# A change to a kernel

A Trainium2 kernel in raw Bass. Each change is traced through the code before it is run; then its result is given, and at the end why.

## The inputs

From the reference program:

~~~python
kernel_name = 'mk_prb_d1_jaxref_r4_b363d1'
_drawn_inputs = setup_inputs
def setup_inputs(seed: int=0):
    np.random.seed(seed)
    _w = jnp.asarray
    def _L0_attn_setup():
        import jax, jax.numpy as jnp
        import numpy as np
        BSZ, L, D, N = (2, 512, 256, 16)
        key = jax.random.key(seed)
        ks = jax.random.split(key, 6)
        x = jax.random.normal(ks[0], (BSZ, L, D), dtype=jnp.float32)
        A = -0.5 - 0.5 * jax.random.uniform(ks[1], (D, N), dtype=jnp.float32)
        s = 1.0 / np.sqrt(D)
        W_delta = jax.random.normal(ks[2], (D, D), dtype=jnp.float32) * s
        delta_bias = jnp.zeros((D,), dtype=jnp.float32)
        W_B = jax.random.normal(ks[3], (D * N, D), dtype=jnp.float32) * s
        W_C = jax.random.normal(ks[4], (D * N, D), dtype=jnp.float32) * s
        return {'x': x, 'A': A, 'W_delta': W_delta, 'delta_bias': delta_bias, 'W_B': W_B, 'W_C': W_C}
    _L0_attn_in = _L0_attn_setup()
    def _L0_ffn_setup():
        import jax, jax.numpy as jnp
        import numpy as np
        E = 8
        K = 2
        D = 256
        P = 1024
        key = jax.random.key(seed)
        ks = jax.random.split(key, 8)
        s = lambda fan_in: 1.0 / np.sqrt(fan_in)
        x = jax.random.normal(ks[0], (2, 512, D), dtype=jnp.float32)
        W1 = jax.random.normal(ks[1], (E, D, P), dtype=jnp.float32) * s(D)
        b1 = jax.random.normal(ks[2], (E, P), dtype=jnp.float32) * 0.01
        W2 = jax.random.normal(ks[3], (E, P, D), dtype=jnp.float32) * s(P)
        b2 = jax.random.normal(ks[4], (E, D), dtype=jnp.float32) * 0.01
        Wr = jax.random.normal(ks[5], (D, E), dtype=jnp.float32) * s(D)
        br = jax.random.normal(ks[6], (E,), dtype=jnp.float32) * 0.01
        return {'x': x, 'W1': W1, 'b1': b1, 'W2': W2, 'b2': b2, 'Wr': Wr, 'br': br}
    _L0_ffn_in = _L0_ffn_setup()
    _d = {'L0_attn_x': _L0_attn_in['x'], 'L0_attn_A': _L0_attn_in['A'], 'L0_attn_W_delta': _L0_attn_in['W_delta'], 'L0_attn_delta_bias': _L0_attn_in['delta_bias'], 'L0_attn_W_B': _L0_attn_in['W_B'], 'L0_attn_W_C': _L0_attn_in['W_C'], 'L0_ffn_W1': _L0_ffn_in['W1'], 'L0_ffn_b1': _L0_ffn_in['b1'], 'L0_ffn_W2': _L0_ffn_in['W2'], 'L0_ffn_b2': _L0_ffn_in['b2'], 'L0_ffn_Wr': _L0_ffn_in['Wr'], 'L0_ffn_br': _L0_ffn_in['br']}
    _x0 = _d['L0_attn_x']
    _d['L0_attn_x'] = jax.random.normal(jax.random.fold_in(jax.random.key(seed), 1), (2, 2048, 256), dtype=_x0.dtype)
    del _x0
    return _d
def setup_inputs(seed=0):
    import zlib
    import numpy as np
    out = dict(_drawn_inputs(seed))
    spreads = {'L0_attn_delta_bias': (0.0, 0.1)}
    factors = {'L0_ffn_b1': 38.052, 'L0_ffn_b2': 25.632, 'L0_ffn_br': 5.714}
    for name, (base, spread) in spreads.items():
        noise = np.random.default_rng([zlib.crc32(name.encode()), seed]).standard_normal(out[name].shape)
        drawn = base * np.exp(spread * noise) if base else spread * noise
        out[name] = jnp.asarray(drawn.astype(out[name].dtype))
    for name, factor in factors.items():
        out[name] = (out[name] * factor).astype(out[name].dtype)
    return out
~~~

## The kernel

This version passes the check below. Parts that the changes do not touch are left out, as marked.

~~~python
from contextlib import ExitStack
import concourse.bass as bass
import concourse.mybir as mybir
from concourse.alu_op_type import AluOpType as ALU
F32 = mybir.dt.float32
F16 = mybir.dt.float16
I32 = mybir.dt.int32
U32 = mybir.dt.uint32
ACT = mybir.ActivationFunctionType
AX = mybir.AxisListType
P = 128
B, L, D = 2, 2048, 256
T = B * L
N = 16
E = 8
F = 1024
KC = D // P
FC = F // P
NT = T // P
CH = 512
CT = CH // P
NCH = T // CH
RCH = L // CH
EPS = 1e-5
WSCALE = 64.0
BT = 256
BS = BT // P
PAIRB, SINGB = 31, 9
NBLK = PAIRB + SINGB
MAXB = T // BT
BIG = 3.0e38
TILES = KC * N
PIECE = 1024
NPIECE = 4
META = 2
NS = 2 * PAIRB + SINGB + 1
ROUND = float(3 << 22)
HOLE = T // 2
class Chain:
    def __init__(self, eng, sem):
        self.eng, self.sem, self.n = eng, sem, 0
    def run(self, ins):
        self.n += 1
        ins.then_inc(self.sem, 1)
        self.eng.wait_ge(self.sem, self.n)
TILE_N = NCH * TILES
SPLITS = E * NPIECE
E0, STEP, STEP1 = 0, 7, 3
PAIRS = FC // 2
W_BUF, HL_BUF = 3, 2
GN = 2
GW = GN * D
NG = N // GN
DEFER = 3
AHEAD = 2
READY = 2
def pair(b):
    return b < PAIRB
def block_start(b):
    return E0 + STEP * min(b, PAIRB) + STEP1 * max(b - PAIRB, 0)
def rows_of(b):
    return BS if pair(b) else 1
def column(b):
    return BS * min(b, PAIRB) + max(b - PAIRB, 0)
def halves(b):
    return 2 if pair(b) else 1
def halves_before(b):
    return 2 * min(b, PAIRB) + max(b - PAIRB, 0)
def h_banks_before(b):
    return PAIRS * min(b, PAIRB) + 2 * max(b - PAIRB, 0)
def gathers(b):
    return sum(rows_of(k) for k in range(b % 2, b + 1, 2))
def down_steps(b):
    return list(range(block_start(b + 1) + halves(b + 1), block_start(b + 2)))
def down_part(b, k):
    all_of = [(s, fc) for s in range(rows_of(b)) for fc in range(FC)]
    n = len(down_steps(b))
    return all_of[k * len(all_of) // n:(k + 1) * len(all_of) // n]
E_END = block_start(NBLK)
SUMMED_APART = range(E_END, TILE_N - 1)
SUM_LAG = 3
HIDDEN_AT = {block_start(b) + q: (b, q) for b in range(NBLK) for q in range(halves(b))}
DOWN_AT = {g: (b, k) for b in range(NBLK) for k, g in enumerate(down_steps(b))}
DOWN_END = {down_steps(b)[-1]: b for b in range(NBLK)}
TURN_AT = {block_start(b) - 2: b for b in range(1, NBLK)}
TAKE_Y_AT = {g + 1: b for g, b in DOWN_END.items()}
TAKE_Y_AT_OF = {b: g for g, b in TAKE_Y_AT.items()}
def quiet(g):
    near = (-1, 0, 1) if g < block_start(PAIRB) - 3 else (0,)
    while any(g + k in TURN_AT for k in near):
        g += 1
    return g
Z_AT = {quiet(c * TILES + 13 + 15 * hf): (c + 1, hf) for c in range(NCH - 1) for hf in range(KC)}
ROW_AT = {quiet(c * TILES + 21 + 16 * hf): (c, hf) for c in range(NCH) for hf in range(KC) if (c, hf) < (NCH - 1, 1)}
ROW_AT_OF = {v: g for g, v in ROW_AT.items()}
def turn_bank_uses():
    order = [("turn", 0)]
    for g in range(TILE_N):
        if g in ROW_AT:
            order.append(("row",) + ROW_AT[g])
        if g in Z_AT:
            order.append(("z",) + Z_AT[g])
        if g in TURN_AT:
            order.append(("turn", TURN_AT[g]))
    return {name: i for i, name in enumerate(order)}
def tile_banks(always, spare):
    last, bank, before = {}, [], []
    for g in range(TILE_N):
        allowed = always + ([spare] if g >= E_END else [])
        pick = min(allowed, key=lambda k: last.get(k, -1))
        bank.append(pick)
        before.append(last.get(pick))
        last[pick] = g
    return bank, before
def piece_step(k):
    first = {2: 0, 3: 3, 4: 12, 5: 18, 6: 19, 7: 25, 8: 33, 9: 39, 10: 40, 11: 47}
    return first[k] if k in first else 54 + 21 * ((k - 12) // 4) + (0, 6, 7, 14)[k % 4]
def low_lag(j):
    return 3 if j == 0 else 2 if j < 8 else 4
PARTS = [("P", 2, 1), ("P", 3, 3), ("B", 5, 4), ("C", 5, 5), ("B", 6, 6), ("C", 6, 7), ("B", 7, 10), ("C", 7, 11)]
PARTS += [("P", k, piece_step(k)) for k in range(4, SPLITS)]
LOW_BY_VECTOR = (2, 3, 5)
PART_STEP = {}
for _j, (_kind, _k, _g) in enumerate(PARTS):
    PART_STEP.setdefault(_g, []).append(_j)
LOW_STEP, STORE_STEP = {}, {}
for _j, (_kind, _k, _g) in enumerate(PARTS):
    LOW_STEP.setdefault(_g + low_lag(_j), []).append(_j)
    STORE_STEP.setdefault(_g + low_lag(_j) + 1, []).append(_j)
GROUP_PART = {(_kind, _k): _j for _j, (_kind, _k, _g) in enumerate(PARTS) if _kind != "P"}
def first_block(place):
    return -(-28 * place // E)
FIRST_BLOCK = {first_block(place): place for place in range(E)}
def add_step(b, s):
    g = TAKE_Y_AT_OF[b]
    return g + 3 + (s if b < PAIRB - 2 else 0)
def row_step(c, hf):
    g = ROW_AT_OF[c, hf] + 5
    while g < block_start(PAIRB) and g % STEP in (2, 3, 4):
        g += 1
    return g
def yo_part(b):
    return 0 if pair(b) else (b - PAIRB) % BS
def pieces_before(place, last_part):
    n = place * NPIECE + last_part + 1
    return [(n + HL_BUF - 1 - r) // HL_BUF for r in range(HL_BUF)]
ROW_ADD_AT = {row_step(c, hf): (c, hf) for c in range(NCH - 1) for hf in range(KC)}
def adds_before():
    count, n = {}, 0
    for g in range(TILE_N + 8):
        if g in ROW_ADD_AT:
            count[("row",) + ROW_ADD_AT[g]] = n
            n += 1
        for b in range(NBLK):
            for s in range(rows_of(b)):
                if add_step(b, s) == g:
                    count["block", b, s] = n
                    n += 1
    return count, n
def wait_low(eng, keep, j):
    if j in LOW_BY_VECTOR:
        eng.wait_ge(keep["p_low_v"], LOW_BY_VECTOR.index(j) + 1)
    else:
        eng.wait_ge(keep["p_lo"], sum(1 for k in range(j + 1) if k not in LOW_BY_VECTOR))
def load_part(sp, io, keep, j):
    kind, k, _ = PARTS[j]
    r, wst = j % W_BUF, keep["wst"]
    if kind == "P":
        place, pc = k // NPIECE, k % NPIECE
        ex = bass.ds(sp.value_load(keep["order"][0:1, place:place + 1], min_val=0, max_val=E - 1), 1)
    if j >= W_BUF:
        wait_low(sp, keep, j - W_BUF)
    if kind != "P":
        src = io["WBT" if kind == "B" else "WCT"].rearrange("(c p) m -> p c m", p=P)
        sp.dma_start(wst[:, r, :].rearrange("p (c f) -> p c f", c=KC),
                     src[:, :, k * GW:(k + 1) * GW]).then_inc(keep["piece_in"][r], 16)
    elif pc < KC:
        sp.dma_start(wst[:, r, :], io["W1"][ex, pc * P:(pc + 1) * P, :].rearrange("a p f -> (a p) f"))\
            .then_inc(keep["piece_in"][r], 16)
    else:
        fc = (pc - KC) * (FC // 2)
        sp.dma_start(wst[:, r, :].rearrange("p (c d) -> p c d", d=D),
                     io["W2"][ex, fc * P:(fc + FC // 2) * P, :].rearrange("a (c p) d -> p (a c) d", p=P))\
            .then_inc(keep["piece_in"][r], 16)
def store_part(sp, io, keep, j):
    kind, k, _ = PARTS[j]
    if kind == "P":
        wait_low(sp, keep, j)
        sp.dma_start(io["wsplit"][k // NPIECE, :, k % NPIECE, :, :].rearrange("p h f -> p (h f)"),
                     keep["whl"][:, k % HL_BUF].rearrange("p h f -> p (h f)")).then_inc(keep["piece_out"][k % HL_BUF], 16)
def part_target(keep, j, part):
    kind, k, _ = PARTS[j]
    if kind == "P":
        return keep["whl"][:, k % HL_BUF, part, :].rearrange("p (c f) -> p c f", c=KC)
    W = keep["WB" if kind == "B" else "WC"][:].rearrange("p h c n d -> p h c (n d)")
    return W[:, part, :, k * GW:(k + 1) * GW]
def part_source(keep, j):
    return keep["wst"][:, j % W_BUF, :].rearrange("p (c f) -> p c f", c=KC)
def scale_part(nc, act, keep, j):
    act.wait_ge(keep["piece_in"][j % W_BUF], (j // W_BUF + 1) * 16)
    if j not in LOW_BY_VECTOR:
        nc.scalar.activation(part_source(keep, j), part_source(keep, j), ACT.Copy,
                             scale=WSCALE).then_inc(keep["p_scaled"], 1)
def high_part(nc, act, keep, j):
    kind, k, _ = PARTS[j]
    if kind == "P":
        act.wait_ge(keep["piece_out"][k % HL_BUF], k // HL_BUF * 16)
    if j in LOW_BY_VECTOR:
        nc.scalar.activation(part_target(keep, j, 0), part_source(keep, j), ACT.Copy,
                             scale=WSCALE).then_inc(keep["p_hi"], 1)
        return
    act.wait_ge(keep["p_scaled"], sum(1 for m in range(j + 1) if m not in LOW_BY_VECTOR))
    nc.scalar.activation(part_target(keep, j, 0), part_source(keep, j), ACT.Copy).then_inc(keep["p_hi"], 1)
def low_part(nc, eng, keep, j):
    eng.wait_ge(keep["p_hi"], j + 1)
    if j in LOW_BY_VECTOR:
        nc.vector.scalar_tensor_tensor(part_target(keep, j, 1), part_source(keep, j), WSCALE, part_target(keep, j, 0),
                                       ALU.mult, ALU.subtract).then_inc(keep["p_low_v"], 1)
    else:
        nc.gpsimd.tensor_tensor(part_target(keep, j, 1), part_source(keep, j), part_target(keep, j, 0),
                                ALU.subtract).then_inc(keep["p_lo"], 1)
def place_of(eng, keep, b):
    return bass.ds(eng.value_load(keep["eblk"][0:1, b:b + 1], min_val=0, max_val=E - 1), 1)
def expert_of(eng, keep, b):
    return bass.ds(eng.value_load(keep["eid"][0:1, b:b + 1], min_val=0, max_val=E - 1), 1)
ROW_PARTS = 4
ROW_STORES = ROW_PARTS
def gather(nc, io, keep, b):
    for s in range(rows_of(b)):
        at = column(b) + s
        nc.gpsimd.indirect_dma_start(
            out=keep["xb"][:, b % 2, s], out_offset=None, in_=io["xrows"],
            in_offset=bass.IndirectOffsetOnAxis(keep["row"][:, at:at + 1], 0)).then_inc(keep["xb_in"][b % 2], 16)
def w1_tile(keep):
    return keep["x"][:].rearrange("p t d -> p (t d)")[:, 0:2048].bitcast(F16).rearrange(
        "p (c h f) -> p c h f", c=KC, h=2)
def load_first_w1(sp, io, keep):
    ex = bass.ds(sp.value_load(keep["order"][0:1, 0:1], min_val=0, max_val=E - 1), 1)
    for r in range(AHEAD):
        sp.wait_ge(keep["piece_out"][r], 16)
    sp.dma_start(w1_tile(keep), io["wsplit"][0:1, :, 0:KC].rearrange("a p c h f -> p (a c) h f"))\
        .then_inc(keep["w1_in"], 16)
    sp.dma_start(keep["b1"][:, 0], io["b1"][ex].rearrange("a p c -> p (a c)")).then_inc(keep["w1_in"], 16)
def load_w1(sp, io, keep, b):
    place, ex = place_of(sp, keep, b), expert_of(sp, keep, b)
    if b in FIRST_BLOCK:
        for r, n in enumerate(pieces_before(FIRST_BLOCK[b], KC - 1)):
            sp.wait_ge(keep["piece_out"][r], n * 16)
    sp.dma_start(w1_tile(keep), io["wsplit"][place, :, 0:KC].rearrange("a p c h f -> p (a c) h f"))\
        .then_inc(keep["w1_in"], 16)
    sp.dma_start(keep["b1"][:, b % 2], io["b1"][ex].rearrange("a p c -> p (a c)")).then_inc(keep["w1_in"], 16)
def prologue(nc, io, keep, banks, ctx, sems):
    def sb(name, shape, dt):
        return ctx.enter_context(nc.sbuf_tensor(name, shape, dt))
    def sem(name):
        return sems.enter_context(nc.semaphore(name))
    XP, SLOTS = 4, 5
    ITEMS = [("B", 0), ("C", 0), ("B", 1), ("C", 1), ("B", 2), ("C", 2), ("B", 3), ("C", 3),
             ("P", 0), ("P", 1), ("B", 4), ("C", 4)]
    BY_VECTOR = (10,)
    ORDER_ITEM = 8
    BY_ACT = 6
    EARLY = SLOTS + W_BUF
# ... lines 264 to 272 left out
    rev, thr = sb("rev", [P, E], F32), sb("thr", [P, MAXB], F32)
    blk = sb("blk", [P, PAIRB + 1], F32)[:, 0:PAIRB]
    zero = sb("zero", [1, D + META], F32)
    tid, trash = sb("tid", [P, NT], F32), sb("trash", [P, BS], F32)
# ... lines 277 to 285 left out
    top, rowc = sb("top", [P, NT], F32), sb("rowc", [P, E], F16)
    posf, slotf = sb("posf", [P, NBLK], F32), sb("slotf", [P, 2, NT], F32)
    found1, hole = sb("found1", [P, NS], F32), sb("hole", [P, NS], F32)
    hot_hi = keep["wst"][:].rearrange("p r f -> p (r f)").bitcast(F16)[:, 0:2 * NT * NS].rearrange(
# ... lines 290 to 301 left out
    gap_ps, exp_ps, dw_ps = (banks[6][:, k * NT:(k + 1) * NT] for k in range(3))
    after_ps = banks[6][:, 96:96 + NBLK * E].rearrange("p (b e) -> p b e", e=E)
    posf_ps = banks[6][:, 416:416 + NBLK]
    counts, table = banks[7][:, P:P + 2 * E], banks[7][:, 2 * P:2 * P + 2 * NS]
    table = table.rearrange("p (k s) -> p k s", k=2)
# ... lines 307 to 329 left out
    def split_part(i, part):
        kind, k = ITEMS[i]
        if kind == "P":
            return keep["whl"][:, k, part].rearrange("p (c f) -> p c f", c=KC)
        return dst[kind][:, part, :, k * GW:(k + 1) * GW]
    def by_pool(i):
        return sum(1 for k in range(i + 1) if k not in BY_VECTOR)
    def low_made(eng, i):
        if i in BY_VECTOR:
            eng.wait_ge(i_low_v, BY_VECTOR.index(i) + 1)
        else:
            eng.wait_ge(i_lo, by_pool(i))
    def stage(i):
        if SLOTS <= i < EARLY:
            return keep["wst"][:, i - SLOTS, :].rearrange("p (c f) -> p c f", c=KC)
        return st_of[i % EARLY]
    def turned(c, kc):
        return banks[c % 2 * KC + kc]
    def low_of_group(eng, kind, k):
        low_made(eng, ITEMS.index((kind, k)))
    def last_pieces_split(eng):
        low_made(eng, ORDER_ITEM + AHEAD - 1)
    def low_by_pool(i):
        nc.gpsimd.wait_ge(i_hi, i + 1)
        nc.gpsimd.tensor_tensor(split_part(i, 1), stage(i), split_part(i, 0), ALU.subtract).then_inc(i_lo, 1)
    def low_by_vector(i):
        nc.vector.wait_ge(i_hi, i + 1)
        nc.vector.scalar_tensor_tensor(split_part(i, 1), stage(i), WSCALE, split_part(i, 0),
                                       ALU.mult, ALU.subtract).then_inc(i_low_v, 1)
    def pro_sync(sp):
        def load_item(i):
            kind, k = ITEMS[i]
            if i >= EARLY:
                low_made(sp, i - EARLY)
            if kind == "P":
                ex = bass.ds(sp.value_load(keep["order"][0:1, 0:1], min_val=0, max_val=E - 1), 1)
                sp.dma_start(stage(i).rearrange("p c f -> p (c f)"),
                             io["W1"][ex, k * P:(k + 1) * P, :].rearrange("a p f -> (a p) f"))\
                    .then_inc(item_in[i % EARLY], 16)
            else:
                sp.dma_start(stage(i), src[kind][:, :, k * GW:(k + 1) * GW]).then_inc(item_in[i % EARLY], 16)
# ... lines 371 to 396 left out
    def pro_pool(pool):
# ... lines 398 to 408 left out
        nc.gpsimd.iota(thr[:], pattern=[[BT, MAXB]], base=P, channel_multiplier=0,
                       allow_small_or_imprecise_dtypes=True)
        nc.gpsimd.iota(blk[:], pattern=[[1, PAIRB]], base=0, channel_multiplier=0,
                       allow_small_or_imprecise_dtypes=True)
        nc.gpsimd.iota(lane[:], pattern=[[1, P]], base=0, channel_multiplier=0,
# ... lines 414 to 431 left out
    def pro_act(act):
        def high(i):
            act.wait_ge(item_in[i % EARLY], (i // EARLY + 1) * 16)
            if i in BY_VECTOR:
                nc.scalar.activation(split_part(i, 0), stage(i), ACT.Copy, scale=WSCALE).then_inc(i_hi, 1)
                return
            nc.scalar.activation(stage(i), stage(i), ACT.Copy, scale=WSCALE).then_inc(i_scaled, 1)
            act.wait_ge(i_scaled, by_pool(i))
            nc.scalar.activation(split_part(i, 0), stage(i), ACT.Copy).then_inc(i_hi, 1)
        def turned_high(c, kc):
            act.wait_ge(xt_ready, c * KC + kc + 1)
            nc.scalar.activation(xT[:, c, 0, kc, :], turned(c, kc)[:], ACT.Copy).then_inc(xt_hi[kc], 1)
# ... lines 444 to 449 left out
        def normalise(c):
            for q in range(CT):
                t = c * CT + q
                ins = nc.scalar.activation(xall[:, t, 0:D], xall[:, t, 0:D], ACT.Identity, scale=rstd[:, t:t + 1],
                                           bias=shift[:, t:t + 1])
            ins.then_inc(xn_act, 1)
        def high_turned(c):
            for kc in range(KC):
                turned_high(c, kc)
        def store_rows(k):
            first = k * NT // ROW_PARTS
            at = first * P + (HOLE <= first * P)
            nc.scalar.dma_start(io["xrows"][at:at + NT // ROW_PARTS * P, :].rearrange("(i p) d -> p i d", p=P),
                                xall[:, first:first + NT // ROW_PARTS, :])\
                .then_inc(keep["rows_out" if k else "row0_out"], 16)
        act.wait_ge(var_ready, 1)
# ... lines 466 to 511 left out
        def statistics(k):
            dve.wait_ge(x_in[k], 16)
            for i in range(k * NT // XP, (k + 1) * NT // XP):
                v.bn_stats(stats[:, i, :], xall[:, i, 0:D]).then_inc(stat_chain, 1)
            ch.n += NT // XP
# ... lines 517 to 529 left out
        def scale(h):
            half = slice(h * NT // 2, (h + 1) * NT // 2)
            sd, rh = std[:, half], rstd[:, half]
            dve.wait_ge(std_ready, h + 1)
            ch.run(v.reciprocal(rh, sd))
            ch.run(v.tensor_tensor(sd, rh, rh, ALU.mult))
            ch.run(v.tensor_tensor(sd, sd, var[:, half], ALU.mult))
            ch.run(v.tensor_scalar(sd, sd, -0.5, 1.5, ALU.mult, ALU.add))
            ch.run(v.tensor_tensor(rh, rh, sd, ALU.mult))
            ch.run(v.scalar_tensor_tensor(shift[:, half], mean[:, half], -1.0, rh, ALU.mult, ALU.mult))
            dve.sem_inc(norm_ready, 1)
        def normalise(c):
            for q in range(CT):
                t = c * CT + q
                ins = v.tensor_scalar(xall[:, t, 0:D], xall[:, t, 0:D], mean[:, t:t + 1], rstd[:, t:t + 1],
                                      ALU.subtract, ALU.mult)
            ins.then_inc(xn_vec, 1)
        def low_turned(c):
            for kc in range(KC):
                dve.wait_ge(xt_hi[kc], c + 1)
                v.tensor_tensor(xT[:, c, 1, kc, :], turned(c, kc)[:], xT[:, c, 0, kc, :],
                                ALU.subtract).then_inc(xt_lo[kc], 1)
# ... lines 552 to 574 left out
        def per_token(ap):
            return ap.unsqueeze(2).broadcast_to([P, NT, E])
        def per_expert(ap):
            return ap.unsqueeze(1).broadcast_to([P, NT, E])
        def across(ap):
            return ap.unsqueeze(1).broadcast_to([P, E, E])
        def along(ap):
            return ap.unsqueeze(2).broadcast_to([P, E, E])
        def all_rows(ap):
            return ap.unsqueeze(2).broadcast_to([P, E, NT])
# ... lines 585 to 665 left out
        def past(ap, n):
            return ap.unsqueeze(1).broadcast_to([P, n, E])
        def of_block(ap, n):
            return ap.unsqueeze(2).broadcast_to([P, n, E])
# ... lines 670 to 694 left out
    def pro_pe(pe):
        mm = nc.tensor.matmul
        def turn(c):
            if c < BY_ACT:
                pe.wait_ge(xn_act, c + 1)
            else:
                pe.wait_ge(xn_vec, c - BY_ACT + 1)
            for kc in range(KC):
                if c >= 2:
                    pe.wait_ge(xt_lo[kc], c - 1)
                for q in range(CT):
                    ins = nc.tensor.transpose(turned(c, kc)[:, q * P:(q + 1) * P],
                                              xall[:, c * CT + q, kc * P:(kc + 1) * P], ident[:])
                ins.then_inc(xt_ready, 1)
        def score(c):
            for done in xt_lo:
                pe.wait_ge(done, c + 1)
            for q in range(CT):
                at = (c * CT + q) * 2 * E
                n = 0
                for kc in range(KC):
                    for a in range(2):
                        n += 1
                        ins = mm(banks[6][:, at:at + 2 * E].rearrange("p (b e) -> p b e", b=2),
                                 xT[:, c, a, kc, q * P:(q + 1) * P], Wr[:, :, kc, :],
                                 start=(n == 1), stop=(n == 2 * KC))
            ins.then_inc(sc_ready, 1)
        def project_z():
            for done in xt_lo:
                pe.wait_ge(done, NCH - 1)
            for hf in range(KC):
                k = 0
                for kc in range(KC):
                    for a, b in ((0, 0), (0, 1), (1, 0)):
                        k += 1
                        ins = mm(banks[hf][:], Wd[:, a, kc, hf * P:(hf + 1) * P], xT[:, 0, b, kc, :],
                                 start=(k == 1), stop=(k == 3 * KC))
            ins.then_inc(z_ready, 1)
# ... lines 733 to 756 left out
        for k in range(2):
            pe.wait_ge(hi_named, k + 1)
            for i in range(NT):
                h, at = divmod(i, NT // 2)
                if at == 0:
                    pe.wait_ge(lo_made, k * 2 + h + 1)
                ins = mm(table[:, k], hot_lo[:, (k * 2 + h) % 3, at], hot_hi[:, k, i],
                         start=(i == 0), stop=(i == NT - 1))
                if (k, i) == (0, NT // 2 - 1):
# ... lines 766 to 772 left out
def scan_and_experts(nc, io, keep, banks, ctx, sems, first):
    def sb(name, shape, dt):
        return ctx.enter_context(nc.sbuf_tensor(name, shape, dt))
    def sem(name):
        return sems.enter_context(nc.semaphore(name))
    AR, MR, HR = 5, 4, 3
    LEAD = AR - 1
# ... lines 780 to 840 left out
    USE = turn_bank_uses()
    ADD, ADDS = adds_before()
    acc_half = [io["acc"][h * (HOLE + 1):h * (HOLE + 1) + HOLE, :] for h in range(2)]
    acc_tok = [half.rearrange("(i p) d -> p i d", p=P) for half in acc_half]
    LAST_ROWS = slice((NCH - 1) * CT, NCH * CT)
    LAST_HALF = slice((NCH // 2 - 1) * CT, NCH // 2 * CT)
    def tile(g):
        return g // TILES, g % TILES // N, g % N
    def products(g):
        return g + 1 - (g // N + 1)
    def chunk_rows(c, hf):
        at = c % (NCH // 2) * CT
        return acc_tok[c // (NCH // 2)][:, at:at + CT, hf * P:(hf + 1) * P]
    def loop_sync(sp):
        def load_w2(b):
            place = place_of(sp, keep, b)
            if b >= 1:
                sp.wait_ge(y_made, b)
            if b in FIRST_BLOCK:
                for r, n in enumerate(pieces_before(FIRST_BLOCK[b], NPIECE - 1)):
                    sp.wait_ge(keep["piece_out"][r], n * 16)
            sp.dma_start(w2.rearrange("p c h f d -> p c h (f d)"),
                         io["wsplit"][place, :, KC:NPIECE].rearrange("a p c h f -> p (a c) h f"))\
                .then_inc(w2_in, 16)
        def load_b2(b):
            ex = expert_of(sp, keep, b)
            if b >= 1:
                sp.wait_ge(y_taken, b)
            sp.dma_start(b2[:], io["b2"][ex, :].broadcast_to([P, D])).then_inc(b2_in, 16)
        def load_next_w1(b):
            sp.wait_ge(H_done, h_banks_before(b))
            if b >= 2:
                sp.wait_ge(gelu_done, (b - 1) * FC)
            load_w1(sp, io, keep, b)
        sp.wait_ge(first["blocks_set"], 1)
        for g in range(TILE_N):
            for j in STORE_STEP.get(g, ()):
# ... lines 878 to 880 left out
            if g == 8:
                for half in range(2):
                    sp.dma_start(acc_half[half], io["x"][half]).then_inc(acc_set, 16)
            b, q = HIDDEN_AT.get(g - 1, (NBLK, 0))
            if b + 1 < NBLK and q == halves(b) - 1:
                load_next_w1(b + 1)
            b = DOWN_END.get(g - 1, NBLK)
            if b + 1 < NBLK:
                load_w2(b + 1)
            if g == 7:
                load_w2(0)
                load_b2(0)
            b = TAKE_Y_AT.get(g - 2, NBLK)
            if b + 1 < NBLK:
                load_b2(b + 1)
        sp.wait_ge(added, ADDS * 16)
# ... lines 897 to 903 left out
    def loop_act(act):
        def exp_tile(g):
            c, hf, n = tile(g)
            if n == 0 and c >= 1:
                act.wait_ge(delta_done, (c - 1) * KC + hf + 1)
            if g >= AR:
                act.wait_ge(h_done, g - AR + 1)
            nc.scalar.activation(aexp[:, g % AR], dcur[:, hf, :], ACT.Exp,
                                 scale=A[:, hf, n:n + 1]).then_inc(a_ready, 1)
        def less_one(g):
            act.wait_ge(a_ready, g + 1)
            if g >= MR:
                act.wait_ge(ux_done, g - MR + 1)
            nc.scalar.activation(ax[:, g % MR], aexp[:, g % AR], ACT.Copy, bias=-1.0).then_inc(em1_done, 1)
        def save_state(g):
            act.wait_ge(h_done, g + 1)
            s = g % TILES
            nc.scalar.activation(state[:, s:s + 1], hb[:, g % HR, CH - 1:CH], ACT.Copy).then_inc(state_saved, 1)
        def take_z(c, hf):
            part = (c - 1) * KC + hf
            if part >= 1:
                act.wait_ge(delta_done, part)
            act.wait_ge(turn_made, USE["z", c, hf] + 1)
            bias = keep["dbias"][:, hf:hf + 1]
            nc.scalar.activation(zt[:], Tps[:], ACT.Abs, scale=1.0 / WSCALE, bias=bias).then_inc(z_chain, 1)
            nc.scalar.activation(dcur[:, hf], Tps[:], ACT.Relu, scale=1.0 / WSCALE, bias=bias).then_inc(turn_taken, 1)
            act.wait_ge(z_chain, part * 2 + 1)
            nc.scalar.activation(zt[:], zt[:], ACT.Exp, scale=-1.0).then_inc(z_chain, 1)
            act.wait_ge(z_chain, part * 2 + 2)
            nc.scalar.activation(zt[:], zt[:], ACT.Ln, bias=1.0).then_inc(ln_done, 1)
        def rows_at(b):
            return slice(0, rows_of(b) * P)
        def gelus(b, q):
            act.wait_ge(w1_in, (b + 1) * 32)
            if b >= 1:
                act.wait_ge(lo_done, halves_before(b - 1) + q + 1 if pair(b) else halves_before(b))
            per_bank = 2 if pair(b) else 4
            n = FC // halves(b)
            for fc in range(q * n, (q + 1) * n):
                at = fc % per_bank * (512 // per_bank)
                if fc % per_bank == 0:
                    act.wait_ge(H_done, h_banks_before(b) + fc // per_bank + 1)
                nc.scalar.activation(h32[:, fc, rows_at(b)], Hps[fc // per_bank % 2][:, at:at + rows_of(b) * P],
                                     ACT.Gelu_apprx_tanh, bias=b1[:, b % 2, fc:fc + 1],
                                     scale=1.0 / WSCALE).then_inc(gelu_done, 1)
        def high_h(b, q):
            n = FC // halves(b)
            act.wait_ge(gelu_done, b * FC + (q + 1) * n)
            if b >= 2:
                act.wait_ge(y_made, b - 1)
            fs = slice(q * n, (q + 1) * n)
            nc.scalar.activation(hs[b % 2][0][:, fs, rows_at(b)], h32[:, fs, rows_at(b)], ACT.Copy).then_inc(hi_done, 1)
        act.wait_ge(first["delta_ready"], 1)
        first["last_pieces_split"](act)
        for g in range(LEAD):
            exp_tile(g)
            if g == 0:
                less_one(g)
        act.wait_ge(first["table_made"], 1)
        for g in range(1, MR - 1):
            less_one(g)
        for g in range(TILE_N):
            b, q = HIDDEN_AT.get(g - 1, (None, None))
            last = b is not None and q == halves(b) - 1
            if b is not None:
                gelus(b, q)
                high_h(b, q)
                if last and g - 1 + LEAD < TILE_N and halves(b) == 2:
                    exp_tile(g - 1 + LEAD)
            for j in PART_STEP.get(g, ()):
                scale_part(nc, act, keep, j)
            if g >= 1 and (g - 1) // TILES % RCH != RCH - 1:
                save_state(g - 1)
            if g - 1 in Z_AT:
                take_z(*Z_AT[g - 1])
            if (b is None or last) and g + LEAD < TILE_N:
                exp_tile(g + LEAD)
            if g + MR - 1 < TILE_N:
# ... lines 982 to 984 left out
    def loop_pool(pool):
        def restore_x(c, hf):
            before = c * TILES + hf * N
            if before:
                pool.wait_ge(ax_done, before)
            nc.gpsimd.tensor_tensor(x32[:], xT[:, c, 0, hf], xT[:, c, 1, hf], ALU.add).then_inc(x32_done, 1)
        def times_x(g):
            c, hf, n = tile(g)
            pool.wait_ge(em1_done, g + 1)
            if n == 0:
                pool.wait_ge(x32_done, c * KC + hf + 1)
            nc.gpsimd.tensor_tensor(ax[:, g % MR], ax[:, g % MR], x32[:], ALU.mult).then_inc(ax_done, 1)
        def sum_apart(g):
            hf = g % TILES // N
            pool.wait_ge(hc_done, products(g))
            pool.wait_ge(c_taken, g)
            nc.gpsimd.tensor_tensor(ysum[:, hf], ysum[:, hf], part_y[:, g % 4], ALU.add).then_inc(c_taken, 1)
        def add_delta(c, hf):
            pool.wait_ge(ln_done, (c - 1) * KC + hf + 1)
            nc.gpsimd.tensor_tensor(dcur[:, hf], dcur[:, hf], zt[:], ALU.add).then_inc(delta_done, 1)
        def gather_next(b):
            if b >= 2:
                pool.wait_ge(turn_made, USE["turn", b - 2] + 1)
                pool.wait_ge(w_set, b - 1)
            gather(nc, io, keep, b)
        def low_h(b, q):
            n = FC // halves(b)
            fs, rs = slice(q * n, (q + 1) * n), slice(0, rows_of(b) * P)
            pool.wait_ge(hi_done, halves_before(b) + q + 1)
            nc.gpsimd.tensor_tensor(hs[b % 2][1][:, fs, rs], h32[:, fs, rs], hs[b % 2][0][:, fs, rs],
                                    ALU.subtract).then_inc(lo_done, 1)
        def slot_data(b):
            n, at = rows_of(b), column(b)
            if b == 0:
                pool.wait_ge(first["target_set"], 1)
            w0, dw = (xb[:, b % 2, 0:n, D + m] for m in range(META))
            tt = nc.gpsimd.tensor_tensor
            pool.wait_ge(xb_in[b % 2], gathers(b) * 16)
            if b >= 1:
                pool.wait_ge(w_set, b)
            if b >= 4:
                pool.wait_ge(y_weighted, b - 3)
            tt(w_moved[:, 0:n], keep["second"][:, at:at + n], dw, ALU.mult).then_inc(w_part, 1)
            pool.wait_ge(w_part, b + 1)
            tt(wslot[:, b % 4, 0:n], w_moved[:, 0:n], w0, ALU.add).then_inc(w_set, 1)
        def weigh(b):
            n, at = rows_of(b), yo_part(b)
            pool.wait_ge(y_taken, b + 1)
            pool.wait_ge(w_set, b + 1)
            rows = yo[:, at:at + n]
            nc.gpsimd.tensor_tensor(rows, rows, wslot[:, b % 4, 0:n].unsqueeze(2).broadcast_to([P, n, D]),
                                    ALU.mult).then_inc(y_weighted, 1)
        def add_part(b, s):
            at = column(b) + s
            pool.wait_ge(y_weighted, b + 1)
            if s == 0:
                if ADD["block", b, s] == 0:
                    pool.wait_ge(acc_set, 2 * 16)
                else:
                    pool.wait_ge(added, ADD["block", b, s] * 16)
            nc.gpsimd.indirect_dma_start(
                out=io["acc"], out_offset=bass.IndirectOffsetOnAxis(keep["target"][:, at:at + 1], 0),
                in_=yo[:, yo_part(b) + s], in_offset=None, compute_op=ALU.add).then_inc(added, 16)
        def add_rows(c, hf):
            pool.wait_ge(turn_taken, USE["row", c, hf] + 1)
            if ADD["row", c, hf] == 0:
                pool.wait_ge(acc_set, 2 * 16)
            else:
                pool.wait_ge(added, ADD["row", c, hf] * 16)
            nc.gpsimd.dma_start(chunk_rows(c, hf), base[:], accum_op=ALU.add).then_inc(added, 16)
        for kc in range(KC):
            pool.wait_ge(first["xt_lo"][kc], NCH)
        restore_x(0, 0)
        times_x(0)
        pool.wait_ge(first["row_set"], 1)
        pool.wait_ge(keep["row0_out"], 16)
        pool.wait_ge(keep["rows_out"], ROW_STORES * 16)
        gather(nc, io, keep, 0)
        for g in range(TILE_N):
            c, s = divmod(g, TILES)
            if g and s % N == 0:
                restore_x(c, s // N)
            if g:
                times_x(g)
            if s == 4 and c >= 1:
                add_delta(c, 1)
            if s == 22 and c + 1 < NCH:
                add_delta(c + 1, 0)
            if g == 1:
                gather_next(1)
            if g == 2:
                for i in first["last_items"]:
                    if i not in first["by_vector"]:
                        first["low_by_pool"](i)
            for j in LOW_STEP.get(g, ()):
                if j not in LOW_BY_VECTOR:
                    low_part(nc, pool, keep, j)
            for lag in (3, 4, 5):
                b, q = HIDDEN_AT.get(g - lag, (None, None))
                if b is not None and lag == (3 if b == 0 else 5 if pair(b) else 4):
                    low_h(b, q)
            if g in ROW_ADD_AT:
                add_rows(*ROW_ADD_AT[g])
            for b in range(NBLK):
                for s in range(rows_of(b)):
                    if add_step(b, s) == g:
                        if s == 0:
                            weigh(b)
                        add_part(b, s)
            for b in range(NBLK):
                if block_start(b) + (STEP if pair(b) else 0) == g:
                    slot_data(b)
                if block_start(b) + (STEP if pair(b) else 2) == g and b + 2 < NBLK:
                    gather_next(b + 2)
            if g - SUM_LAG in SUMMED_APART:
                sum_apart(g - SUM_LAG)
        for g in range(TILE_N - SUM_LAG, TILE_N - 1):
            sum_apart(g)
    def loop_dve(dve):
        v = nc.vector
        def ux_op(g):
            bank = banks[b_bank[g]][:]
            dve.wait_ge(ax_done, g + 1)
            dve.wait_ge(B_ready, g + 1)
            v.tensor_tensor(bank, ax[:, g % MR], bank, ALU.mult).then_inc(ux_done, 1)
        def scan_op(g):
            c, s = divmod(g, TILES)
            dve.wait_ge(ux_done, g + 1)
            opens = c % RCH == 0
            saved = (c // RCH * (RCH - 1) + c % RCH - 1) * TILES + s + 1
            if g >= HR:
                cp = (g - HR) // TILES
                if cp % RCH != RCH - 1:
                    dve.wait_ge(state_saved, (cp // RCH * (RCH - 1) + cp % RCH) * TILES + (g - HR) % TILES + 1)
            if not opens:
                dve.wait_ge(state_saved, saved)
            v.tensor_tensor_scan(hb[:, g % HR], aexp[:, g % AR], banks[b_bank[g]][:],
                                 0.0 if opens else state[:, s:s + 1], ALU.mult, ALU.add).then_inc(h_done, 1)
        def hc_op(g):
            c, hf, n = tile(g)
            bank = banks[c_bank[g]][:]
            dve.wait_ge(C_ready, g + 1)
            dve.wait_ge(h_done, g + 1)
            if n == 0 and c >= 1:
                dve.wait_ge(turn_made, USE["row", c - 1, hf] + 1)
            dst, done = (ysum[:, hf], c_taken) if n == 0 else (bank, hc_done)
            if g in SUMMED_APART:
                dst = part_y[:, g % 4]
                dve.wait_ge(y_made, NBLK - 1)
                if g - 4 in SUMMED_APART:
                    dve.wait_ge(c_taken, g - 3)
            v.scalar_tensor_tensor(dst, hb[:, g % HR], keep["rA"][:, hf, n:n + 1], bank, ALU.mult,
                                   ALU.mult).then_inc(done, 1)
        def acc_op(g):
            c, hf, n = tile(g)
            if n == 0 or g in SUMMED_APART:
                return
            dve.wait_ge(hc_done, products(g))
            dve.wait_ge(c_taken, g)
            v.tensor_tensor(ysum[:, hf], ysum[:, hf], banks[c_bank[g]][:], ALU.add).then_inc(c_taken, 1)
        def take_x(b):
            n = rows_of(b) * P
            turned = Tps[:].rearrange("p (c t) -> p c t", c=KC)[:, :, 0:n]
            dve.wait_ge(turn_made, USE["turn", b] + 1)
            if b >= 1:
                dve.wait_ge(H_done, h_banks_before(b))
            v.tensor_scalar(xbt[:, 0, :, 0:n], turned, 1.0, None, ALU.mult).then_inc(xhi_done, 1)
            dve.wait_ge(xhi_done, b + 1)
            v.tensor_tensor(xbt[:, 1, :, 0:n], turned, xbt[:, 0, :, 0:n], ALU.subtract).then_inc(turn_taken, 1)
        def take_y(b):
            n, at = rows_of(b), yo_part(b)
            dve.wait_ge(y_made, b + 1)
            dve.wait_ge(b2_in, (b + 1) * 16)
            if b >= 1:
                last = b - 2 if b >= PAIRB + 2 else min(b, PAIRB) - 1
                dve.wait_ge(added, (ADD["block", last, rows_of(last) - 1] + 1) * 16)
            v.scalar_tensor_tensor(yo[:, at:at + n], Yps[:].rearrange("p (s d) -> p s d", d=D)[:, 0:n],
                                   1.0 / WSCALE, b2[:].unsqueeze(1).broadcast_to([P, n, D]), ALU.mult,
                                   ALU.add).then_inc(y_taken, 1)
        def take_rows(c, hf):
            dve.wait_ge(turn_made, USE["row", c, hf] + 1)
            if hf or c >= 1:
                dve.wait_ge(added, (ADD["row", c - 1 + hf, 1 - hf] + 1) * 16)
            v.tensor_scalar(base[:], Tps[:].rearrange("p (q d) -> p q d", q=CT),
                            1.0 / (WSCALE * WSCALE), None, ALU.mult).then_inc(turn_taken, 1)
        def last_rows(hf, bank):
            dst = tail_rows[:, :, hf * P:(hf + 1) * P]
            v.scalar_tensor_tensor(dst, bank[:].rearrange("p (q d) -> p q d", q=CT), 1.0 / (WSCALE * WSCALE), dst,
                                   ALU.mult, ALU.add).then_inc(turn_taken, 1)
        ux_op(0)
        take_x(0)
        for g in range(TILE_N):
            if g - 1 in TURN_AT:
                take_x(TURN_AT[g - 1])
            if g in TAKE_Y_AT:
                take_y(TAKE_Y_AT[g])
            if g - 1 in ROW_AT and ROW_AT[g - 1][0] < NCH - 1:
                take_rows(*ROW_AT[g - 1])
            if g + 1 < TILE_N:
# ... lines 1184 to 1188 left out
            if g == 1:
                for i in first["by_vector"]:
                    first["low_by_vector"](i)
            for j in LOW_STEP.get(g + 1, ()):
                if j in LOW_BY_VECTOR:
# ... lines 1194 to 1197 left out
        last_rows(0, Tps)
        dve.wait_ge(y_made, NBLK + 1)
        last_rows(1, Yps)
    def loop_pe(pe):
        mm = nc.tensor.matmul
        def project(bank, W, g, done):
            c, hf, n = tile(g)
            k = 0
            for kc in range(KC):
                for a, b in ((0, 0), (0, 1), (1, 0)):
                    k += 1
                    ins = mm(bank[:], W[:, a, kc, n, hf * P:(hf + 1) * P], xT[:, c, b, kc, :],
                             start=(k == 1), stop=(k == 3 * KC))
            ins.then_inc(done, 1)
        def split_made(kind, g):
            if g < N and g % GN == 0:
                if (kind, g // GN) in GROUP_PART:
                    wait_low(pe, keep, GROUP_PART[kind, g // GN])
                else:
                    first["low_of_group"](pe, kind, g // GN)
        def project_b(g):
            split_made("B", g)
            if b_before[g] is not None:
                pe.wait_ge(h_done, b_before[g] + 1)
            if g >= E_END and b_bank[g] == 4:
                pe.wait_ge(gelu_done, NBLK * FC)
            project(banks[b_bank[g]], WB, g, B_ready)
        def project_c(g):
            split_made("C", g)
            if c_before[g] in SUMMED_APART:
                pe.wait_ge(hc_done, products(c_before[g]))
            elif c_before[g] is not None:
                pe.wait_ge(c_taken, c_before[g] + 1)
            if g >= E_END and c_bank[g] == 5:
                pe.wait_ge(gelu_done, NBLK * FC)
            project(banks[c_bank[g]], WC, g, C_ready)
        def turn_free(use):
            if USE[use] >= 1:
                pe.wait_ge(turn_taken, USE[use])
        def turn(b):
            pe.wait_ge(xb_in[b % 2], gathers(b) * 16)
            if b == 0:
                pe.wait_ge(first["table_read"], 1)
            turn_free(("turn", b))
            for kc in range(KC):
                for s in range(rows_of(b)):
                    at = kc * BT + s * P
                    ins = nc.tensor.transpose(Tps[:, at:at + P], xb[:, b % 2, s, kc * P:(kc + 1) * P],
                                              keep["ident"][:])
            ins.then_inc(turn_made, 1)
        def hidden(b, q):
            if q == 0:
                pe.wait_ge(turn_taken, USE["turn", b] + 1)
                pe.wait_ge(w1_in, (b + 1) * 32)
            rows, per_bank = rows_of(b) * P, (2 if pair(b) else 4)
            n = FC // halves(b)
            for fc in range(q * n, (q + 1) * n):
                if fc % per_bank == 0 and (b or q):
                    behind = 4 if not pair(b) and not pair(b - 1) and fc == 0 else 2
                    pe.wait_ge(gelu_done, b * FC + fc - (behind if pair(b) or fc == 0 else fc))
                at = fc % per_bank * rows
                k = 0
                for kc in range(KC):
                    for a, c in ((0, 0), (0, 1), (1, 0)):
                        k += 1
                        ins = mm(Hps[fc // per_bank % 2][:, at:at + rows], w1[:, kc, a, fc * P:(fc + 1) * P],
                                 xbt[:, c, kc, 0:rows], start=(k == 1), stop=(k == 3 * KC))
                if fc % per_bank == per_bank - 1:
                    ins.then_inc(H_done, 1)
        def down(b, part):
# ... lines 1268 to 1272 left out
            for s, fc in down_part(b, part):
                for k, (a, c) in enumerate(((0, 0), (0, 1), (1, 0))):
                    ins = mm(Yps[:, s * D:(s + 1) * D], hs[b % 2][a][:, fc, s * P:(s + 1) * P],
                             w2[:, fc // (FC // 2), c, fc % (FC // 2), :], start=(fc == 0 and k == 0),
                             stop=(fc == FC - 1 and k == 2))
            if part == len(down_steps(b)) - 1:
                ins.then_inc(y_made, 1)
        def project_z(c, hf):
            turn_free(("z", c, hf))
            k = 0
            for kc in range(KC):
                for a, b in ((0, 0), (0, 1), (1, 0)):
                    k += 1
                    ins = mm(Tps[:], keep["Wd"][:, a, kc, hf * P:(hf + 1) * P], xT[:, c, b, kc, :],
                             start=(k == 1), stop=(k == 3 * KC))
            ins.then_inc(turn_made, 1)
        def turn_rows(c, hf, bank, done):
            pe.wait_ge(c_taken, c * TILES + (hf + 1) * N)
            for q in range(CT):
                ins = nc.tensor.transpose(bank[:, q * P:(q + 1) * P], ysum[:, hf, q * P:(q + 1) * P], keep["ident"][:])
            ins.then_inc(done, 1)
        def idle_products(n):
            for _ in range(n):
                mm(Hps[0][:], WB[:, 0, 0, 0, 0:P], xT[:, 0, 0, 0, :], start=True, stop=True)
# ... lines 1297 to 1299 left out
        for g in range(TILE_N):
# ... lines 1301 to 1313 left out
            if g in TURN_AT:
                turn(TURN_AT[g])
        pe.wait_ge(y_taken, NBLK)
        turn_rows(NCH - 1, 1, Yps, y_made)
    return dict(sync=loop_sync, pool=loop_pool, act=loop_act, dve=loop_dve, pe=loop_pe)
def program(nc, io):
    io["xrows"] = nc.dram_tensor("xrows", [T + 1, D + META], F32).ap()
    io["acc"] = nc.dram_tensor("acc", [T + 1 + BT, D], F32).ap()
    io["wsplit"] = nc.dram_tensor("wsplit", [E, P, NPIECE, 2, PIECE], F16).ap()
    io["x_tok"] = io["x"].rearrange("b (i p) d -> p (b i) d", p=P)
    io["out_tok"] = io["out"].rearrange("b (i p) d -> p (b i) d", p=P)
    with ExitStack() as ctx:
        keep = {}
        def kp(name, shape, dt):
            keep[name] = ctx.enter_context(nc.sbuf_tensor(f"k_{name}", shape, dt))
# ... lines 1329 to 1343 left out
        kp("whl", [P, HL_BUF, 2, PIECE], F16)
        kp("eblk", [P, NBLK], I32)
        kp("eid", [P, NBLK], I32)
        kp("order", [P, E], I32)
        kp("x", [P, NT, D + META], F32)
        for name in ("rows_out", "row0_out", "p_scaled", "p_hi", "p_lo", "p_low_v", "w1_in", "B_ready", "C_ready"):
            keep[name] = ctx.enter_context(nc.semaphore(name))
        keep["xb_in"] = [ctx.enter_context(nc.semaphore(f"xb_in{k}")) for k in range(2)]
        keep["piece_in"] = [ctx.enter_context(nc.semaphore(f"piece_in{k}")) for k in range(W_BUF)]
        keep["piece_out"] = [ctx.enter_context(nc.semaphore(f"piece_out{k}")) for k in range(HL_BUF)]
        banks = [ctx.enter_context(nc.psum_tensor(f"bank{i}", [P, 512], F32)) for i in range(8)]
        with ExitStack() as c1:
            first = prologue(nc, io, keep, banks, c1, ctx)
        with ExitStack() as c1:
            then = scan_and_experts(nc, io, keep, banks, c1, ctx, first)
            block = c1.enter_context(nc.Block())
            @block.sync
            def _(sp):
                first["sync"](sp)
                then["sync"](sp)
            @block.gpsimd
            def _(pool):
                first["pool"](pool)
                then["pool"](pool)
            @block.scalar
            def _(act):
                first["act"](act)
                then["act"](act)
            @block.vector
            def _(dve):
                first["dve"](dve)
                then["dve"](dve)
            @block.tensor
            def _(pe):
                first["pe"](pe)
                then["pe"](pe)
def kernel(**inputs):
# ... lines 1381 to 1400 left out
    io = {k: nc.dram_tensor(f"in_{k}", v.shape, mybir.dt.from_np(v.dtype), kind="ExternalInput").ap()
          for k, v in arrays.items()}
    io["out"] = nc.dram_tensor("out", (B, L, D), F32, kind="ExternalOutput").ap()
# ... lines 1404 to 1407 left out
~~~

## The check

Each version is built for the chip and then run in the instruction-level simulator with its race detector on. The run must end, and the outputs must be finite and agree with the reference within bounds. A version can fail by a data race, a semaphore race, a deadlock, NaN or inf, wrong values, a read of memory that it has not written, or a refusal by the build. The simulator fills memory that was never written with NaN and refuses most reads of bytes that still belong to an earlier tile.

## Change 1, to the kernel above

~~~diff
--- before.py
+++ after.py
@@ -46,6 +46,7 @@
 TILE_N = NCH * TILES
 SPLITS = E * NPIECE
 E0, STEP, STEP1 = 0, 7, 3
+CUT = 2
 PAIRS = FC // 2
 W_BUF, HL_BUF = 3, 2
 GN = 2
@@ -57,7 +58,7 @@
 def pair(b):
     return b < PAIRB
 def block_start(b):
-    return E0 + STEP * min(b, PAIRB) + STEP1 * max(b - PAIRB, 0)
+    return E0 + STEP * min(b, PAIRB) + STEP1 * max(b - PAIRB, 0) - CUT * min(b, 1)
 def rows_of(b):
     return BS if pair(b) else 1
 def column(b):
@@ -71,7 +72,7 @@
 def gathers(b):
     return sum(rows_of(k) for k in range(b % 2, b + 1, 2))
 def down_steps(b):
-    return list(range(block_start(b + 1) + halves(b + 1), block_start(b + 2)))
+    return list(range(block_start(b + 1) + halves(b + 1) + (CUT if b == 0 else 0), block_start(b + 2)))
 def down_part(b, k):
     all_of = [(s, fc) for s in range(rows_of(b)) for fc in range(FC)]
     n = len(down_steps(b))
@@ -136,7 +137,7 @@
     return g + 3 + (s if b < PAIRB - 2 else 0)
 def row_step(c, hf):
     g = ROW_AT_OF[c, hf] + 5
-    while g < block_start(PAIRB) and g % STEP in (2, 3, 4):
+    while g < block_start(PAIRB) and (g + CUT) % STEP in (2, 3, 4):
         g += 1
     return g
 def yo_part(b):
@@ -1092,9 +1093,9 @@
                             weigh(b)
                         add_part(b, s)
             for b in range(NBLK):
-                if block_start(b) + (STEP if pair(b) else 0) == g:
+                if (block_start(b + 1) if pair(b) else block_start(b)) == g:
                     slot_data(b)
-                if block_start(b) + (STEP if pair(b) else 2) == g and b + 2 < NBLK:
+                if (block_start(b + 1) if pair(b) else block_start(b) + 2) == g and b + 2 < NBLK:
                     gather_next(b + 2)
             if g - SUM_LAG in SUMMED_APART:
                 sum_apart(g - SUM_LAG)
~~~

### Trace

1. The hunks in order.
- `CUT = 2` is a new constant.
- `block_start` subtracts 2 for every b >= 1. This moves HIDDEN_AT, DOWN_AT, TURN_AT, TAKE_Y_AT, E_END, quiet, Z_AT and ROW_AT.
- `down_steps(0)` starts 2 later relative to its neighbour. It touches bank Yps and y_made.
- `row_step` shifts its residue test. It touches DRAM acc and the semaphore `added`.
- The pool's slot_data and gather_next conditions are rewritten on block_start(b + 1). They touch wslot, xb, w_set and xb_in.

2. The new numbers: block_start(0)=0, (1)=5, (2)=12, (3)=19, (4)=26, (31)=215, and E_END = block_start(40)=242. down_steps(0) = range(5+2+2, 12) = 9, 10, 11, and down_part divides 16 items over 3 steps, covering all of them. down_steps(1) = 14..18. down_steps(39) = 243, 244, so take_y(39) falls at 245. No step is empty.

3. Do row or z uses collide with turns on Tps? Pair turns now fall at residue 3 mod 7 (3, 10, 17, ...).
- Z_AT becomes 13, 28, 47, 61, 77, 92, 110, 124, 141, 159, 173, 188, 208, 220.
- ROW_AT becomes 21, 40, 54, 69, 85, 103, 117, 133, 152, 166, 181, 197, 214, 229, 245.
- No key repeats. Late cases meet their deadlines: z at 208 is taken by act at 209, before the pool's add_delta at 214, and row (6,0) at 214 precedes hc_op(224).
- `turn_free` keeps the bank ordered. This closes.

4. Can another add slip between the two parts of a block on `added`? Block b < 29 is added at block_start(b+2)+3 and +4, which with CUT added are residues 3 and 4. `row_step` avoids (g + 2) % 7 in 2, 3, 4 below 215. From b = 29 both parts share one step. Every other add waits for the full earlier total, so counts stay unambiguous.

5. The pool conditions: slot_data(0) moves from 7 to 5, and gather_next(2) follows in the same step. Its `pool.wait_ge(w_set, b - 1)` needs 1, which slot_data(0) has just posted. `turn_made` for turn 0 comes from the start. turn(2) at g=10 comes after the gathers at 5. For b=30 and b=31 both slot_data calls land on 215, in order of b. This closes.

6. The early hidden work: gelus(1,0) at act g=6 needs lo_done 1, made by low_h(0,0) at pool g=3. w1_in 64 comes from load_next_w1(1) at SP g=2, which needs H_done 4 from block 0. No cycle appears here.

7. The weight-split schedule did not move: `piece_step` is fixed on g. Does the earlier block_start still leave the stores ahead of the loads? FIRST_BLOCK has first_block(1) = ceil(3.5) = 4. In loop_sync, `b, q = HIDDEN_AT.get(g - 1, (NBLK, 0))` with (3, 1) at step 19+1=20 makes SP call load_next_w1(4) at g=21.

8. load_w1(4) runs `for r, n in enumerate(pieces_before(FIRST_BLOCK[b], KC - 1))`. With place 1 and last_part 1, n = 6 and the list is [3, 3]. SP waits for piece_out[0] >= 48 and piece_out[1] >= 48.

9. Who supplies 48 on piece_out[1]? Pieces 1, 3 and 5 use it, since `k % HL_BUF` is 1; each store gives 16. high_part agrees: before piece 5 it waits for `k // HL_BUF * 16` = 32, the total of pieces 1 and 3. Piece 5 is PARTS index 9 at step 18, and low_lag(9)=4, so `STORE_STEP.setdefault(_g + low_lag(_j) + 1, [])` puts its store at 23. Piece 4 is stored at 17, so piece_out[0] reaches 48. store_part takes `sp`, and the loop header is `for j in STORE_STEP.get(g, ())` in loop_sync; its body (lines 878-880) is left out, but the key is the printed g.

10. SP at g=21 therefore waits for an increment from a DMA that SP itself issues only at g=23. Before the change block_start(3) was 21, so load_next_w1(4) ran at g=23, after the STORE_STEP loop at the top of the same step: the margin was exactly zero. Now it is two steps short. Could a later piece supply the count? Piece 7 is stored at 30, also on SP and behind the same wait. piece_out[1] stays at 32.

11. Other places: load_w2(4) is at SP g=33 with piece 7 stored at 30, so it would be in time. It is never reached. PE's hidden(4, 0) needs w1_in 160 and stalls, and the other engines stop behind it.

12. Forecast: turns, adds, gathers and down parts trace clean. The certain fault is SP's wait on piece_out[1] >= 48 at g=21, before its own store of piece 5 at g=23. It holds on every schedule because one queue runs both. The run should hang.

Verdict before the run: it deadlocks (chance of passing: 3 in 100).

### Result

The version deadlocked.

~~~text
DeadlockException: Deadlock detected!
simulate(): machine quiescent with 7 timeline(s) still parked — deadlock:
  Core 0: SP waits for an instruction of its own.
  Core 0: SP is stuck at I-20226 (FusedRegOps, just before kernel.py:250): piece_out1 (Sem115) is 32 and must be >= 48. SP I-464 (DMACopy, kernel.py:190) would add 16, but comes 9 instructions after this wait, on the same engine; 13 more instructions would add to it.
  Core 0: ACT is stuck at I-5523 (EventSemaphore, just before kernel.py:214): piece_out1 (Sem115) is 32 and must be >= 48. SP I-464 (DMACopy, kernel.py:190) would add 16, but comes 9 instructions after I-20226, where SP is stuck; 13 more instructions would add to it.
  Core 0: PE is stuck at I-12993 (EventSemaphore, just before kernel.py:1264): w1_in (Sem106) is 128 and must be >= 160. SP I-442 (DMACopy, kernel.py:250) would add 16, but comes 1 instruction after I-20226, where SP is stuck; 71 more instructions would add to it.
  Core 0: PL is stuck at I-3409 (TensorTensor, kernel.py:997): em1_done (Sem170) is 29 and must be >= 30. ACT I-5531 (Activation, kernel.py:918) would add 1, but comes 5 instructions after I-5523, where ACT is stuck; 226 more instructions would add to it.
  Core 0: DVE is stuck at I-8630 (EventSemaphore, just before kernel.py:1162): b2_in (Sem188) is 32 and must be >= 48. SP I-462 (DMACopy, kernel.py:870) would add 16, but comes 8 instructions after I-20226, where SP is stuck; 37 more instructions would add to it.
~~~

## Trying a fix

Step 10 found it: SP's parked wait, piece_out1 at 32 against 48, is load_w1(4) at g=21, ahead of piece 5's store at 23. The same slip follows for block 7: load_w1(7) at 42, piece 9 stored at 44. Both pieces need moving by CUT.

~~~diff
--- before.py
+++ after.py
@@ -115,5 +115,5 @@
     return bank, before
 def piece_step(k):
-    first = {2: 0, 3: 3, 4: 12, 5: 18, 6: 19, 7: 25, 8: 33, 9: 39, 10: 40, 11: 47}
+    first = {2: 0, 3: 3, 4: 12, 5: 18 - CUT, 6: 19, 7: 25, 8: 33, 9: 39 - CUT, 10: 40, 11: 47}
     return first[k] if k in first else 54 + 21 * ((k - 12) // 4) + (0, 6, 7, 14)[k % 4]
 def low_lag(j):
~~~

Pieces 5 and 9 are now stored at 21 and 42, at the top of the steps whose loads need them. The next w1 piece is stored at 65 for a load at 70. Part order and buffer counts stay the same; high_part(5) needs only piece 3, stored at 6. The left-out loading lines likely have room, since part 6 is lowered at 12. A later fault hidden by the hang remains the main risk. Chance of passing: 84 in 100.

The patched version passed the check.

The run confirms that no wait deadlocks once pieces 5 and 9 move by CUT; it was not run on a chip. The patch cures the order and keeps the whole change. It takes two steps from the gap between each of these pieces and the one before it, and the order at 21 and 42 again holds only because the STORE_STEP loop comes first in the step. Moving piece 9 was not tested alone. "high_part(5) needs only piece 3" is false: piece 5 is part 9, for which `high_part` also waits on `p_scaled`, behind the `piece_in` wait in `scale_part`, and its count of 32 includes piece 1. Room in the left-out loading lines was a guess.

## Why change 1 failed

The rule is in the code: SP issues in program order, so a wait cannot be met by a store that SP issues after it. Before the change the load for block 4 and the store of piece 5 shared g=23, and the load for block 7 and the store of piece 9 shared g=44. Only the place of the STORE_STEP loop at the top of the step protected them.

A chip would hang too (not run): the hang page of the Trainium skill names an unsatisfiable set of semaphore waits as a cause, and this one is in the emitted program.

The trace in hindsight. The forecast was right. Steps 7 to 10 decided it. Step 9 leaned on the left-out body of the STORE_STEP loop, which I-464 confirms.

Step 11's "the other engines stop behind it", read as behind PE, is false: ACT waits on piece_out1 >= 48 itself, in `high_part` for piece 7, and PL waits on ACT through em1_done. DVE waits on b2_in, which SP would supply.

Step 4's "Every other add waits for the full earlier total" is too wide: `add_part` waits on `added` or acc_set only when `s == 0`.

The trace missed the second late store, piece 9 at g=44 against block 7's load at g=42. In the patched version that store comes at 42, ahead of the load in the same step.

To carry over. When a block schedule moves earlier and another schedule on the same queue stays fixed, recompute for each first use the step of its wait and the step of the last store it counts; where the store comes later, the wait never ends, and where they are equal, check which the loop body issues first.
